# A change to a kernel

A Trainium2 kernel in raw Bass. Each change is traced through the code before it is run; then its result is given, and at the end why.

## The inputs

From the reference program:

~~~python
kernel_name = 'mk_seq_postln_d1_jaxref_r8_d3b959'
~~~

The reference program's inputs, by name, type and shape:

~~~text
L0_attn_x: float32 [16, 512, 128]
L0_attn_wq: float32 [128, 1024]
L0_attn_wk_down: float32 [128, 64]
L0_attn_wv_down: float32 [128, 64]
L0_attn_wk_up: float32 [32, 128]
L0_attn_wv_up: float32 [32, 128]
L0_attn_wo: float32 [1024, 128]
L0_ffn_w1_w: float32 [512, 128]
L0_ffn_w1_s: float32 [512]
L0_ffn_w2_w: float32 [512, 128]
L0_ffn_w2_s: float32 [512]
L0_ffn_h1_w: float32 [512, 512]
L0_ffn_h1_s: float32 [512]
L0_ffn_h2_w: float32 [512, 512]
L0_ffn_h2_s: float32 [512]
L0_ffn_w3_w: float32 [128, 512]
L0_ffn_w3_s: float32 [128]
~~~

## The kernel

This version passes the check below. Parts that the changes do not touch are left out, as marked.

~~~python
from contextlib import ExitStack
import concourse.bass as bass
from concourse import mybir
F32 = mybir.dt.float32
F32R = mybir.dt.float32r
I32 = mybir.dt.int32
ALU = mybir.AluOpType
ACT = mybir.ActivationFunctionType
AX_X = mybir.AxisListType.X
P = 128
LOWEST = -3.0e38
EPS = 1e-5
RSQRT_MAGIC = 0x5F3759DF
NEWTON = 3
class Count:
    def __init__(self, reg, mul=1, add=0):
        self.reg, self.mul, self.add = reg, mul, add
    def __add__(self, n):
        return Count(self.reg, self.mul, self.add + n)
    def __sub__(self, n):
        return self + -n
    def __mul__(self, n):
        return Count(self.reg, self.mul * n, self.add * n)
    __radd__, __rmul__ = __add__, __mul__
    def value(self):
        return (self.reg * self.mul if self.mul != 1 else self.reg) + self.add if self.add else self.reg * self.mul
def value(n):
    return n.value() if isinstance(n, Count) else n
def build_layer(nc, xT, wqT, wk_down, wv_down, wk_upT, wv_upT, wo, w1T, w1_s, w2T, w2_s, h1T, h1_s, h2T, h2_s, w3T,
                w3_s, out):
    NB, D, T = xT.shape
    HD, H, _ = wqT.shape
    L = wk_upT.shape[1]
    G = wk_down.shape[1] // L
    R = H // G
    F = w1T.shape[1]
    FC = F // P
    NI = T // P
    K3 = 3 * L
    K3M = K3 + 2
    SCALE = float(HD) ** -0.5
    PREP_MQ = 1 + 2 * 3 * G + 2
    PREP_WVO = PREP_MQ + H + 2 + G + 1
    PREP_RAW = PREP_WVO + 4 + 2 * FC + 2 + 2
    PREP_ALL = PREP_RAW + 4 + 3
    NM_STEPS = 2 + P // 32
    NEWTON_STEPS = 4 * NEWTON
    assert D == P and HD == P and FC == 2 * G and T == 512 and R * L == P and 2 * R * NI == 32 and G == 2 and NB % 2 == 0
    items = [(g, i, j) for g in range(G) for i in range(NI) for j in range(i + 1)]
    NK = len(items)
    units = [(g, i) for g in range(G) for i in range(NI)]
    NU = len(units)
# ... lines 53 to 55 left out
    NX = len(max_units)
    XG = NX // G
    NKG = NK // G
    max_at = [2, 1, 1, 1, 2, 1, 1, 1, 1, 1]
    NM_AT = 4
    OUT_AT, VAR_AT, Q_AT, X_AT = 2, 4, 5, 8
    XL = sum(max_at[NM_AT + 1:])
    assert len(max_at) == NKG and sum(max_at) == XG
    with ExitStack() as ctx:
        def sb(name, shape, dt=F32):
            return ctx.enter_context(nc.sbuf_tensor(name, shape, dt))
        def pb(name, shape=(P, 512)):
            return ctx.enter_context(nc.psum_tensor(name, list(shape), F32))
        def sem(name):
            return ctx.enter_context(nc.semaphore(name))
# ... lines 71 to 81 left out
        w1_hi, w1_lo = sb("w1_hi", [P, F], F32R), sb("w1_lo", [P, F], F32R)
        w2_hi, w2_lo = sb("w2_hi", [P, F], F32R), sb("w2_lo", [P, F], F32R)
        h1_hi, h1_lo = sb("h1_hi", [P, FC, F], F32R), sb("h1_lo", [P, FC, F], F32R)
        h2_hi, h2_lo = sb("h2_hi", [P, FC, F], F32R), sb("h2_lo", [P, FC, F], F32R)
        w3_hi, w3_lo = sb("w3_hi", [P, FC, P], F32R), sb("w3_lo", [P, FC, P], F32R)
        w3_mean = sb("w3_mean", [P, FC])
        s1h = sb("s1h", [P, FC])
        s12h = sb("s12h", [P, FC])
# ... lines 90 to 92 left out
        s3_row = sb("s3_row", [P, P])
        center_f = sb("center_f", [P, P])
        center = sb("center", [P, P], F32R)
        mean_of = sb("mean_of", [P, P])
        max_mask = sb("max_mask", [P, T])
        x_f = sb("x_f", [P, 2, T])
        x_hi = sb("x_hi", [P, 2, T], F32R)
        x_lo = sb("x_lo", [P, 2, T], F32R)
# ... lines 101 to 105 left out
        probs = sb("probs", [P, 4, T])
        rden = sb("rden", [L, 2, T])
        ys = sb("ys", [P, 2, G, T])
# ... lines 109 to 111 left out
        rc = sb("rc", [P, T])
        sq = sb("sq", [P, T])
        rstd = sb("rstd", [P, T])
        x1 = sb("x1", [P, NB * T])
        eps_col = sb("eps_col", [P, 1])
        exact = sb("exact", [1, 1], I32)
        gate = sb("gate", [P, NX + NU])
        tmp = sb("tmp", [P, 8, T])
        c_act = sb("c_act", [P, FC * T], F32R)
        a_hi = [qs[:, 0, c * T:(c + 1) * T] for c in range(FC)]
        a_lo = [qs[:, 0, (FC + c) * T:(FC + c + 1) * T] for c in range(FC)]
# ... lines 123 to 126 left out
        raw_lo = tmp[:, 0:4, :].rearrange("p a n -> p (a n)")
        raw_hi = tmp[:, 4:8, :].rearrange("p a n -> p (a n)")
        wq_raw = raw_lo[:, 0:H * P].rearrange("p (h d) -> p h d", h=H)
        wo_raw = raw_lo[:, H * P:2 * H * P].rearrange("p (h d) -> p h d", h=H)
        t_act = [tmp[:, n, :] for n in range(2)]
        u_act = [tmp[:, 2 + n, :] for n in range(2)]
        g_act = [tmp[:, 4 + n, :] for n in range(2)]
        y_out = [tmp[:, 6 + n, :] for n in range(2)]
        var_eps, var_half = rc, ys[:, 0, 0, :]
        newton_t, three_halves = rstd, ys[:, 0, 1, :]
        newton_y = sb("newton_y", [P, T])
        bank_a, bank_b = pb("bank_a"), pb("bank_b")
        bank_max = [pb("bank_max0"), pb("bank_max1")]
        bank_s = [pb("bank_s0"), pb("bank_s1")]
        bank_pv = [pb("bank_pv0"), pb("bank_pv1")]
        s_load = {n: sem(f"s_load_{n}") for n in ("attn", "small", "w123", "h1", "h2")}
        s_x = sem("s_x")
        s_x_again = sem("s_x_again")
        s_const = sem("s_const")
        s_prep_pe = sem("s_prep_pe")
        s_prep = sem("s_prep")
# ... lines 148 to 163 left out
        s_o, s_rc, s_sq, s_var = sem("s_o"), sem("s_rc"), sem("s_sq"), sem("s_var")
        s_lnv, s_rstd, s_x1 = sem("s_lnv"), sem("s_rstd"), sem("s_x1")
        f_x_hi, f_x_lo = sem("f_x_hi"), sem("f_x_lo")
        f_a, f_b, f_c, f_d = sem("f_a"), sem("f_b"), sem("f_c"), sem("f_d")
        f_t = sem("f_t")
        f_u, f_z, f_ah, f_al = sem("f_u"), sem("f_z"), sem("f_ah"), sem("f_al")
        f_bg, f_bl, f_cg, f_cl = sem("f_bg"), sem("f_bl"), sem("f_cg"), sem("f_cl")
        f_sq, f_var, f_v, f_g, f_n, f_y, f_store = sem("f_sq"), sem("f_var"), sem("f_v"), sem("f_g"), sem("f_n"), sem("f_y"), [sem("f_store0"), sem("f_store1")]
        def wait(eng, s, n):
            if not isinstance(n, int) or n > 0:
                eng.wait_ge(s, value(n))
        def batches(eng, body):
            body(0, 0, False, 2)
            body(1, 1, True, 2)
            with eng.Fori(2, NB - 3, 2) as reg:
                b = Count(reg)
                body(b, 0, True, 2)
                body(b + 1, 1, True, 2)
            body(NB - 2, 0, True, 1)
            body(NB - 1, 1, True, 0)
# ... lines 184 to 220 left out
        def mlp_order(left):
            a = [("a", c) for c in range(FC)] if left else []
            c = [("c", c) for c in range(FC)]
            return a[0:2] + c[0:1] + a[2:3] + c[1:2] + a[3:4] + c[2:]
        block = ctx.enter_context(nc.Block())
        @block.sync
        def _(sp):
            sp.dma_start(x_f[:, 0, :], xT[0]).then_inc(s_x, 16)
            sp.dma_start(wq_raw, wqT).then_inc(s_load["attn"], 16)
            sp.dma_start(wku_f[:], wk_upT).then_inc(s_load["attn"], 16)
            sp.dma_start(wk_f[:], wk_down).then_inc(s_load["attn"], 16)
            sp.dma_start(wv_f[:], wv_down).then_inc(s_load["attn"], 16)
            sp.dma_start(wo_raw, wo).then_inc(s_load["attn"], 16)
            for r in range(R):
                sp.dma_start(wvu_f[:, r, :], wv_upT).then_inc(s_load["attn"], 16)
            sp.dma_start(raw_hi[:, 0:F], w1T).then_inc(s_load["w123"], 16)
            sp.dma_start(raw_hi[:, F:2 * F], w2T).then_inc(s_load["w123"], 16)
            sp.dma_start(raw_hi[:, 2 * F:3 * F].rearrange("p (c n) -> p c n", c=FC), w3T).then_inc(s_load["w123"], 16)
            for dst, src in ((s1h, w1_s), (s2, w2_s), (sh1, h1_s), (sh2, h2_s)):
                sp.dma_start(dst[:], src).then_inc(s_load["small"], 16)
            sp.dma_start(s3_row[:], w3_s.partition_broadcast(P)).then_inc(s_load["small"], 16)
            def stack(n, par, g):
                dst = qs[:, par, g * R * T:(g + 1) * R * T].bitcast(F32).rearrange("p (i h t) -> p i h t", i=NI, h=R)
                for src, row, ready in ((q_hi, 0, s_q_hi), (q_lo, 2 * L, s_q_lo), (q_hi, L, s_q_hi)):
                    wait(sp, ready, G * n + g + 1)
                    view = src[:, g, :].bitcast(F32).rearrange("p (i t) -> p i t", i=NI)
                    for h in range(R):
                        sp.dma_start(dst[row:row + L, :, h, :], view[h * L:(h + 1) * L]).then_inc(s_qdma[g], 16)
            def stack_max(n, par, g):
                wait(sp, s_nm, NM_STEPS * (G * n + g + 1))
                for part in range(2):
                    dst = qs[K3 + part:K3 + part + 1, par, g * R * T:(g + 1) * R * T].bitcast(F32).rearrange(
                        "p (r t) -> p r t", t=P)
                    sp.dma_start(dst, nmT[part * R * NI:(part + 1) * R * NI, :].bitcast(F32)
                                 ).then_inc(s_mdma[g], 16)
            def load_x(n):
                wait(sp, s_v, n)
                sp.dma_start(x_f[:, 0, :], xT[value(n)]).then_inc(s_x, 16)
            stack(0, 0, 0)
            load_x(1)
            stack(0, 0, 1)
            stack_max(0, 0, 0)
            stack(1, 1, 0)
            sp.wait_ge(s_prep_pe, 2)
            sp.dma_start(raw_lo.rearrange("p (c n) -> p c n", c=FC), h1T).then_inc(s_load["h1"], 16)
            sp.wait_ge(s_prep, PREP_RAW)
            sp.dma_start(raw_hi.rearrange("p (c n) -> p c n", c=FC), h2T).then_inc(s_load["h2"], 16)
            def batch(b, par, before, left):
                if left == 2:
                    load_x(b + 2)
                wait(sp, s_o, b)
                sp.dma_start(x_f[:, 1, :], xT[value(b)]).then_inc(s_x_again, 16)
                stack_max(b, par, 1)
                if left:
                    stack(b + 1, 1 - par, 1)
                    stack_max(b + 1, 1 - par, 0)
                if left == 2:
                    stack(b + 2, par, 0)
            batches(sp, batch)
            def store(t, par, before, left):
                wait(sp, f_y, t + 1)
                sp.dma_start(out[value(t)], y_out[par]).then_inc(f_store[par], 16)
            batches(sp, store)
            for par in range(2):
                sp.wait_ge(f_store[par], 16 * (NB // 2 + 1))
        @block.gpsimd
        def _(pool):
            nc.gpsimd.memset(mean_of[:], 1.0 / P).then_inc(s_const, 1)
            nc.gpsimd.memset(center_f[:], -1.0 / P).then_inc(s_const, 1)
            pool.wait_ge(s_const, 2)
            nc.gpsimd.affine_select(out=center_f[:], in_=center_f[:], compare_op=ALU.not_equal, fill=1.0 - 1.0 / P,
                                    base=0, pattern=[[-1, P]], channel_multiplier=1).then_inc(s_const, 1)
            nc.gpsimd.memset(max_mask[:], 0.0).then_inc(s_const, 1)
            pool.wait_ge(s_const, 4)
            tri = max_mask[:, T - P:T]
            nc.gpsimd.affine_select(out=tri, in_=tri, compare_op=ALU.is_ge, fill=LOWEST,
                                    base=0, pattern=[[-1, P]], channel_multiplier=1).then_inc(s_const, 1)
            nc.gpsimd.memset(vs[:, :, :, :, L:2 * L].rearrange("p a i g l -> p (a i g) l"), 1.0).then_inc(s_const, 1)
            pool.wait_ge(s_const, 6)
            nc.gpsimd.memset(ks[K3:K3M, :, :, :].rearrange("p a g t -> p (a g t)").bitcast(F32),
                             1.0).then_inc(s_const, 1)
            def batch(b, par, before, left):
                for u, (g, i) in enumerate(units):
                    k = items.index((g, i, i))
                    wait(pool, s_exp, NK * b + k + 1)
                    nc.gpsimd.tensor_tensor(gate[:, NX + u:NX + u + 1], mean_of[:, 0:1], mean_of[:, 0:1], ALU.mult)
                    tile = probs[:, k % 4, :]
                    nc.gpsimd.affine_select(out=tile, in_=tile, compare_op=ALU.is_ge, fill=0.0, base=0,
                                            pattern=[[0, R], [1, P]], channel_multiplier=-1).then_inc(s_diag, 1)
            batches(pool, batch)
            pool.wait_ge(s_o, NB)
            nc.gpsimd.memset(three_halves, 1.5).then_inc(s_const, 1)
            def tile(t, par, before, left):
                y, v, h = newton_y[:], newton_t[:], var_half
                wait(pool, f_g, 2 * t + 2)
                for n in range(NEWTON):
                    for m, (dst, a, b, op) in enumerate(((v, y, y, ALU.mult), (v, v, h, ALU.mult),
                                                         (v, v, three_halves, ALU.add), (y, v, y, ALU.mult))):
                        wait(pool, f_n, NEWTON_STEPS * t + 4 * n + m)
                        nc.gpsimd.tensor_tensor(dst, a, b, op).then_inc(f_n, 1)
            pool.wait_ge(s_const, 8)
            batches(pool, tile)
        @block.tensor
        def _(pe):
            mm = nc.tensor.matmul
            def three(dst, w_hi, w_lo, m_hi, m_lo, start=True, stop=True):
                mm(dst, w_hi, m_hi, start=start, stop=False)
                mm(dst, w_lo, m_hi, start=False, stop=False)
                return mm(dst, w_hi, m_lo, start=False, stop=stop)
# ... lines 330 to 400 left out
            def batch(b, par, before, left):
                for what, k in steps(before, left):
                    if what == "v":
                        v_proj(b + 1)
                    elif what == "o":
                        out_proj(b - 1, 1 - par, left)
                    elif what == "st":
                        scores(b, par, k)
                    elif what == "pv":
                        g, i, j = items[k]
                        u = units.index((g, i))
                        if j == 0:
                            wait(pe, s_y, NU * b + u - 1)
                        if j == i:
                            wait(pe, s_diag, NU * b + u + 1)
                        else:
                            wait(pe, s_exp, NK * b + k + 1)
                        mm(bank_pv[u % 2][0:2 * L, :], vs[:, par, j, g, :], probs[:, k % 4, :],
                           start=(j == 0), stop=(j == i)).then_inc(s_pv, 1)
                    elif what == "q":
                        q_proj(b + k // G, k % G)
                    elif what == "k":
                        k_proj(b + k // G, k % G, before)
                    elif what == "var":
                        var(b - 1)
                    elif what == "mx":
                        if k < NX:
                            max_unit(b, par, k)
                        else:
                            max_unit(b + 1, 1 - par, k - NX)
# ... lines 431 to 441 left out
            def var(n):
                wait(pe, s_rc, n + 1)
                wait(pe, s_sq, n + 1)
                mm(bank_b[:], mean_of[:], sq[:], start=True, stop=True).then_inc(s_var, 1)
            batches(pe, batch)
            out_proj(NB - 1, (NB - 1) % 2)
            var(NB - 1)
            bank_d, bank_v = bank_a, bank_b
            bank_z = [bank_max, bank_s]
            pe.wait_ge(s_prep, PREP_ALL)
            pe.wait_ge(s_lnv, NB)
            def layer_a(t, par, c):
                if c == 0:
                    wait(pe, f_x_lo, t + 1)
                if c >= 2 or not (isinstance(t, int) and t == 0):
                    wait(pe, f_z, FC * t + c - 1)
                w = slice(c * P, (c + 1) * P)
                three(bank_z[c % 2][0][:], w1_hi[:, w], w1_lo[:, w], x_hi[:, par, :],
                      x_lo[:, par, :]).then_inc(f_a, 1)
                three(bank_z[c % 2][1][:], w2_hi[:, w], w2_lo[:, w], x_hi[:, par, :],
                      x_lo[:, par, :]).then_inc(f_a, 1)
            def layer_h(t, c, w_hi, w_lo, in_hi, in_lo, s_in, s_free, s_done):
                s_free(t, c)
                w = slice(c * P, (c + 1) * P)
                for kc in range(FC):
                    if c == 0:
                        wait(pe, s_in, FC * t + kc + 1)
                    last = three(bank_pv[c % 2][:], w_hi[:, kc, w], w_lo[:, kc, w], in_hi[kc], in_lo[kc],
                                 start=(kc == 0), stop=(kc == FC - 1))
                last.then_inc(s_done, 1)
            def layer_b(t, c):
                def free(t, c):
                    wait(pe, f_cg, FC * t) if c < 2 else wait(pe, f_bg, FC * t + c - 1)
                layer_h(t, c, h1_hi, h1_lo, a_hi, a_lo, f_al, free, f_b)
            def layer_c(t, c):
                def free(t, c):
                    wait(pe, f_bg, FC * (t + 1)) if c < 2 else wait(pe, f_cg, FC * t + c - 1)
                layer_h(t, c, h2_hi, h2_lo, b_hi, b_lo, f_bl, free, f_c)
            def layer_d(t, par):
                wait(pe, f_y, t)
                mm(bank_d[:], center[:], x_hi[:, par, :], start=True, stop=False)
                mm(bank_d[:], center[:], x_lo[:, par, :], start=False, stop=False)
                for kc in range(FC):
                    wait(pe, f_cl, FC * t + kc + 1)
                    last = three(bank_d[:], w3_hi[:, kc, :], w3_lo[:, kc, :], c_hi[kc], c_lo[kc],
                                 start=False, stop=(kc == FC - 1))
                last.then_inc(f_d, 1)
            def f_variance(t):
                wait(pe, f_sq, t + 1)
                wait(pe, f_v, 2 * t)
                mm(bank_v[:], mean_of[:], sq[:], start=True, stop=True).then_inc(f_var, 1)
            flag = pe.value_load(exact[0:1, 0:1], min_val=0, max_val=1)
            def tile(t, par, before, left):
                layer_b(t, 0)
                layer_b(t, 1)
                if before:
                    layer_d(t - 1, 1 - par)
                layer_b(t, 2)
                layer_b(t, 3)
                if before:
                    f_variance(t - 1)
                for layer, c in mlp_order(left):
                    layer_a(t + 1, 1 - par, c) if layer == "a" else layer_c(t, c)
            def mlp():
                for c in range(FC):
                    layer_a(0, 0, c)
                batches(pe, tile)
                layer_d(NB - 1, (NB - 1) % 2)
                f_variance(NB - 1)
            with pe.If(flag > 0):
                mlp()
            with pe.Else():
                mlp()
        @block.scalar
        def _(act):
            A = nc.scalar.activation
            nc.scalar.preload_act_table_set("natural_log_exp_and_others")
            act.wait_ge(s_prep_pe, 1)
            A(mq_f[:], bank_a[:, 0:H * L], ACT.Copy, scale=SCALE).then_inc(s_ln, 1)
            def q_evac(n, g):
# ... lines 522 to 541 left out
            def batch(b, par, before, left):
                for what, k in steps(before, left):
                    if what == "o":
                        first_norm_a(b - 1)
                    elif what == "st":
                        exponentials(b, k)
                    elif what == "den":
                        denominator(b, k)
                    elif what == "q":
                        q_evac(b + k // G, k % G)
                    elif what == "k":
                        k_evac(b + k // G, par if k // G == 2 else 1 - par, k % G)
                    elif what == "var":
                        first_norm_b(b - 1)
# ... lines 556 to 577 left out
            def a_chunk(t, c):
                n = FC * t + c + 1
                wait(act, f_a, 2 * n)
                wait(act, f_u, n - 2)
                A(t_act[c % 2], (bank_max, bank_s)[c % 2][0][:], ACT.Tanh, scale=s1h[:, c:c + 1]).then_inc(f_t, 1)
            def a_round(t, c):
                n = FC * t + c + 1
                wait(act, f_z, n)
                wait(act, f_b, FC * t)
                A(a_hi[c], u_act[c % 2], ACT.Copy).then_inc(f_ah, 1)
            def gelu(t, c, s_in, scale, hi, s_next, s_used, used, s_done):
                wait(act, s_in, FC * t + c + 1)
                wait(act, s_used, used)
                A(g_act[c % 2], bank_pv[c % 2][:], ACT.Gelu, scale=scale[:, c:c + 1])
                wait(act, s_next[0], s_next[1])
                A(hi[c], bank_pv[c % 2][:], ACT.Gelu, scale=scale[:, c:c + 1]).then_inc(s_done, 1)
            def b_chunk(t, c):
                s_used, used = (f_cl, FC * (t - 1) + c + 3) if c < 2 else (f_bl, FC * t + c - 1)
                gelu(t, c, f_b, sh1, b_hi, (f_c, FC * t), s_used, used, f_bg)
            def c_chunk(t, c):
                s_used, used = (f_bl, FC * t + c + 3) if c < 2 else (f_cl, FC * t + c - 1)
                gelu(t, c, f_c, sh2, c_hi, (f_d, t), s_used, used, f_cg)
            def square(t):
                wait(act, f_d, t + 1)
                wait(act, f_var, t)
                A(sq[:], bank_a[:], ACT.Square).then_inc(f_sq, 1)
            def half_variance(t):
                wait(act, f_var, t + 1)
                wait(act, f_y, t)
                A(var_eps[:], bank_b[:], ACT.Copy, bias=EPS).then_inc(f_v, 1)
                A(var_half, bank_b[:], ACT.Copy, bias=-0.5 * EPS, scale=-0.5).then_inc(f_v, 1)
            nc.scalar.preload_act_table_set("gelu_and_others")
            act.wait_ge(s_prep, PREP_ALL)
            for c in range(FC):
                a_chunk(0, c)
                a_round(0, c)
            def act_step(t, layer, c):
                if layer == "a":
                    a_chunk(t + 1, c)
                    if c:
                        a_round(t + 1, c - 1)
                    if c == FC - 1:
                        a_round(t + 1, c)
                else:
                    c_chunk(t, c)
            def tile(t, par, before, left):
                b_chunk(t, 0)
                b_chunk(t, 1)
                if before:
                    square(t - 1)
                b_chunk(t, 2)
                b_chunk(t, 3)
                if before:
                    half_variance(t - 1)
                for layer, c in mlp_order(left):
                    act_step(t, layer, c)
            batches(act, tile)
            square(NB - 1)
            half_variance(NB - 1)
        @block.vector
        def _(dve):
            V = nc.vector
            count = [0]
            def prep(ins):
                count[0] += 1
                ins.then_inc(s_prep, 1)
                dve.wait_ge(s_prep, count[0])
            def split_weight(hi, lo, raw):
                prep(V.tensor_copy(hi, raw))
                prep(V.tensor_tensor(lo, raw, hi.bitcast(F32), ALU.subtract))
            def split_x(n):
                wait(dve, s_x, 16 * (n + 1))
                wait(dve, s_k, G * n)
                V.tensor_copy(x_hi[:, 0, :], x_f[:, 0, :]).then_inc(s_x_hi, 1)
                wait(dve, s_x_hi, n + 1)
                V.tensor_tensor(x_lo[:, 0, :], x_f[:, 0, :], x_hi[:, 0, :].bitcast(F32),
                                ALU.subtract).then_inc(s_x_lo, 1)
# ... lines 655 to 679 left out
            def v_evac(n, par):
                wait(dve, s_v, n + 1)
                wait(dve, s_pv, NK * (n - 1))
                V.tensor_copy(vs[:, par, :, :, 0:L].rearrange("p i g l -> p (i g) l"),
                              bank_a[:, 0:NI * G * L].rearrange("p (a l) -> p a l", l=L)).then_inc(s_v_out, 1)
# ... lines 685 to 692 left out
            def max_unit(n, x):
                wait(dve, s_sx, NX * n + x + 1)
                V.memset(gate[:, x:x + 1], 0.0)
                for m, (g, i, h) in enumerate(max_units[x]):
                    width = (i + 1) * P
                    scores = bank_max[x % 2][:, m * 256:m * 256 + width]
                    at = g * NI * R + i * R + h
                    last = V.tensor_tensor_reduce(scores, scores, max_mask[:, T - width:T], 1.0, LOWEST, ALU.add,
                                                  ALU.max, mx[:, at:at + 1])
                last.then_inc(s_mx, 1)
# ... lines 703 to 726 left out
            minus_max(0, 0)
            for x in range(XG, XG + XL):
                max_unit(0, x)
            dve.wait_ge(s_load["w123"], 48)
            split_weight(w1_hi[:], w1_lo[:], raw_hi[:, 0:F])
            split_weight(w2_hi[:], w2_lo[:], raw_hi[:, F:2 * F])
            dve.wait_ge(s_load["small"], 80)
            w3 = raw_hi[:, 2 * F:3 * F].rearrange("p (c n) -> p c n", c=FC)
            for c in range(FC):
                prep(V.tensor_tensor(w3[:, c, :], w3[:, c, :], s3_row[:], ALU.mult))
            prep(V.tensor_reduce(w3_mean[:], w3, AX_X, ALU.add))
            prep(V.tensor_scalar(w3_mean[:], w3_mean[:], 1.0 / P, None, ALU.mult))
            for c in range(FC):
                prep(V.tensor_scalar(w3[:, c, :], w3[:, c, :], w3_mean[:, c:c + 1], None, ALU.subtract))
            split_weight(w3_hi[:].rearrange("p c n -> p (c n)"), w3_lo[:].rearrange("p c n -> p (c n)"),
                         raw_hi[:, 2 * F:3 * F])
            assert count[0] == PREP_RAW
            def batch(b, par, before, left):
                for what, k in steps(before, left):
                    if what == "v":
                        v_evac(b + 1, 1 - par)
                    elif what == "x":
                        split_x(b + 2)
                    elif what == "q":
                        q_evac(b + k // G, k % G)
                    elif what == "k":
                        k_evac(b + k // G, par if k // G == 2 else 1 - par, k % G)
                    elif what == "var":
                        first_norm(b - 1)
                    elif what == "mx":
                        max_unit(b, k) if k < NX else max_unit(b + 1, k - NX)
                    elif what == "nm":
                        minus_max(b, k) if k < G else minus_max(b + 1, 0)
                    elif what == "y":
                        normalise(b, k, par)
# ... lines 762 to 772 left out
            def first_norm(n):
                wait(dve, s_rstd, n + 1)
                V.tensor_tensor(x1[:, bass.ds(value(n * T), T)], rc[:], rstd[:], ALU.mult).then_inc(s_x1, 1)
            batches(dve, batch)
            normalise(NB, -1, 0)
            dve.wait_ge(s_load["h1"], 16)
            split_weight(h1_hi[:].rearrange("p c n -> p (c n)"), h1_lo[:].rearrange("p c n -> p (c n)"), raw_lo)
            dve.wait_ge(s_load["h2"], 16)
            split_weight(h2_hi[:].rearrange("p c n -> p (c n)"), h2_lo[:].rearrange("p c n -> p (c n)"), raw_hi)
            prep(V.tensor_scalar(s1h[:], s1h[:], 0.5, None, ALU.mult))
            prep(V.tensor_tensor(s12h[:], s1h[:], s2[:], ALU.mult))
            prep(V.memset(exact[:], 0))
            assert count[0] == PREP_ALL
            first_norm(NB - 1)
            def split_x1(t, par):
                wait(dve, f_d, t - 1)
                if isinstance(t, int) and t == 0:
                    dve.wait_ge(s_x1, NB)
                    dve.wait_ge(s_o, NB)
                source = x1[:, bass.ds(value(t * T), T)]
                V.tensor_copy(x_hi[:, par, :], source).then_inc(f_x_hi, 1)
                wait(dve, f_x_hi, t + 1)
                V.tensor_tensor(x_lo[:, par, :], source, x_hi[:, par, :].bitcast(F32), ALU.subtract).then_inc(f_x_lo, 1)
            def a_chunk(t, c):
                z1, z2 = (bank_max, bank_s)[c % 2]
                n = FC * t + c + 1
                wait(dve, f_t, n)
                wait(dve, f_al, n - 2)
                V.scalar_tensor_tensor(u_act[c % 2], t_act[c % 2], 1.0, z1[:], ALU.add, ALU.mult).then_inc(f_u, 1)
                wait(dve, f_u, n)
                V.scalar_tensor_tensor(u_act[c % 2], z2[:], s12h[:, c:c + 1], u_act[c % 2], ALU.mult,
                                       ALU.mult).then_inc(f_z, 1)
            def a_rest(t, c):
                wait(dve, f_ah, FC * t + c + 1)
                V.tensor_tensor(a_lo[c], u_act[c % 2], a_hi[c].bitcast(F32), ALU.subtract).then_inc(f_al, 1)
            def b_chunk(t, c):
                wait(dve, f_bg, FC * t + c + 1)
                V.tensor_tensor(b_lo[c], g_act[c % 2], b_hi[c].bitcast(F32), ALU.subtract).then_inc(f_bl, 1)
            def c_chunk(t, c):
                wait(dve, f_cg, FC * t + c + 1)
                V.tensor_tensor(c_lo[c], g_act[c % 2], c_hi[c].bitcast(F32), ALU.subtract).then_inc(f_cl, 1)
            def guess(t):
                wait(dve, f_v, 2 * t + 2)
                bits = newton_y[:].bitcast(I32)
                V.tensor_scalar(bits, var_eps[:].bitcast(I32), 1, None, ALU.logical_shift_right).then_inc(f_g, 1)
                wait(dve, f_g, 2 * t + 1)
                V.tensor_scalar(bits, bits, -1.0, float(RSQRT_MAGIC), ALU.mult, ALU.add).then_inc(f_g, 1)
            def second_norm(t, par):
                wait(dve, f_n, NEWTON_STEPS * (t + 1))
                wait(dve, f_store[par], 8 * (t - par) + 16)
                V.tensor_tensor(y_out[par], bank_a[:], newton_y[:], ALU.mult).then_inc(f_y, 1)
            for par in range(2):
                V.memset(gate[:, par:par + 1], 0.0).then_inc(f_store[par], 16)
            split_x1(0, 0)
            for c in range(FC):
                a_chunk(0, c)
                a_rest(0, c)
            def tile(t, par, before, left):
                b_chunk(t, 0)
                b_chunk(t, 1)
                if left:
                    split_x1(t + 1, 1 - par)
                b_chunk(t, 2)
                b_chunk(t, 3)
                if before:
                    guess(t - 1)
                for layer, c in mlp_order(left):
                    if layer == "a":
                        a_chunk(t + 1, c)
                        if c:
                            a_rest(t + 1, c - 1)
                        if c == FC - 1:
                            a_rest(t + 1, c)
                    else:
                        c_chunk(t, c)
                if before:
                    second_norm(t - 1, 1 - par)
            batches(dve, tile)
            guess(NB - 1)
            second_norm(NB - 1, (NB - 1) % 2)
def kernel(**inputs):
    import numpy as np
    import concourse.bacc as bacc
    from concourse.bass_utils import run_bass_kernel_spmd
    a = {n: np.asarray(v) for n, v in inputs.items()}
    NB, T, D = a["L0_attn_x"].shape
    HD = a["L0_attn_wk_up"].shape[1]
    H = a["L0_attn_wq"].shape[1] // HD
    F = a["L0_ffn_w1_w"].shape[0]
    FC = F // P
    def columns(s):
        return s.reshape(FC, P).T
    def wide(w):
        return w.T.reshape(w.shape[1] // P, P, w.shape[0]).transpose(1, 0, 2)
# ... lines 867 to 887 left out
    args = {n: nc.dram_tensor(f"{n}_dram", v.shape, F32, kind="ExternalInput").ap() for n, v in laid.items()}
    args["out"] = nc.dram_tensor("out_dram", (NB, D, T), F32, kind="ExternalOutput").ap()
# ... lines 890 to 893 left out
~~~

## The check

Each version is built for the chip and then run in the instruction-level simulator with its race detector on. The run must end, and the outputs must be finite and agree with the reference within bounds. A version can fail by a data race, a semaphore race, a deadlock, NaN or inf, wrong values, a read of memory that it has not written, or a refusal by the build. The simulator fills memory that was never written with NaN and refuses most reads of bytes that still belong to an earlier tile. The race detector takes semaphore waits and drains, with what follows from them, as order. Queue order serves between TensorE's matmuls and transposes, except in the row-tile case below; on another engine it does not order a compute instruction's write after an earlier compute instruction's read, whatever the distance. It also counts as data races, when nothing orders them, two engines on one PSUM bank and 32-partition quadrant, reads included; two matmuls from different row tiles of one tiling mode into one bank and quadrant; and two Pool instructions in which different Q7 cores both read or both write the same 16 partitions, the cores being counted from each operand's start partition. A wait on an engine's compute instruction covers its earlier compute instructions. Most reads of SBUF or PSUM bytes last written under another tensor's name are refused, padding included.

## Change 1, to the kernel above

~~~diff
--- before.py
+++ after.py
@@ -42,7 +42,8 @@
     PREP_MQ = 1 + 2 * 3 * G + 2
     PREP_WVO = PREP_MQ + H + 2 + G + 1
     PREP_RAW = PREP_WVO + 4 + 2 * FC + 2 + 2
-    PREP_ALL = PREP_RAW + 4 + 3
+    PREP_WIDE = PREP_RAW + 4 * FC + 2 + 2 * FC + 2
+    PREP_ALL = PREP_WIDE + 2 + 1
     NM_STEPS = 2 + P // 32
     NEWTON_STEPS = 4 * NEWTON
     assert D == P and HD == P and FC == 2 * G and T == 512 and R * L == P and 2 * R * NI == 32 and G == 2 and NB % 2 == 0
@@ -94,6 +95,7 @@
         center_f = sb("center_f", [P, P])
         center = sb("center", [P, P], F32R)
         mean_of = sb("mean_of", [P, P])
+        unit_128 = sb("unit_128", [P, P])
         max_mask = sb("max_mask", [P, T])
         x_f = sb("x_f", [P, 2, T])
         x_hi = sb("x_hi", [P, 2, T], F32R)
@@ -114,7 +116,6 @@
         rstd = sb("rstd", [P, T])
         x1 = sb("x1", [P, NB * T])
         eps_col = sb("eps_col", [P, 1])
-        exact = sb("exact", [1, 1], I32)
         gate = sb("gate", [P, NX + NU])
         tmp = sb("tmp", [P, 8, T])
         c_act = sb("c_act", [P, FC * T], F32R)
@@ -129,12 +130,15 @@
         wq_raw = raw_lo[:, 0:H * P].rearrange("p (h d) -> p h d", h=H)
         wo_raw = raw_lo[:, H * P:2 * H * P].rearrange("p (h d) -> p h d", h=H)
         t_act = [tmp[:, n, :] for n in range(2)]
-        u_act = [tmp[:, 2 + n, :] for n in range(2)]
+        u_act = [probs[:, c, :] for c in range(FC)]
         g_act = [tmp[:, 4 + n, :] for n in range(2)]
         y_out = [tmp[:, 6 + n, :] for n in range(2)]
-        var_eps, var_half = rc, ys[:, 0, 0, :]
-        newton_t, three_halves = rstd, ys[:, 0, 1, :]
-        newton_y = sb("newton_y", [P, T])
+        var_eps, var_half = sb("var_eps", [P, NI]), sb("var_half", [P, NI])
+        newton_y, newton_t, three_halves = sb("newton_y", [P, NI]), sb("newton_t", [P, NI]), sb("three_halves", [P, NI])
+        diag = rc
+        low_parts = sb("low_parts", [P, 2 + 2 * FC])
+        has_low = sb("has_low", [P, 1])
+        inexact = sb("inexact", [1, 1], I32)
         bank_a, bank_b = pb("bank_a"), pb("bank_b")
         bank_max = [pb("bank_max0"), pb("bank_max1")]
         bank_s = [pb("bank_s0"), pb("bank_s1")]
@@ -168,7 +172,9 @@
         f_t = sem("f_t")
         f_u, f_z, f_ah, f_al = sem("f_u"), sem("f_z"), sem("f_ah"), sem("f_al")
         f_bg, f_bl, f_cg, f_cl = sem("f_bg"), sem("f_bl"), sem("f_cg"), sem("f_cl")
-        f_sq, f_var, f_v, f_g, f_n, f_y, f_store = sem("f_sq"), sem("f_var"), sem("f_v"), sem("f_g"), sem("f_n"), sem("f_y"), [sem("f_store0"), sem("f_store1")]
+        f_sq, f_var, f_v, f_g, f_n = sem("f_sq"), sem("f_var"), sem("f_v"), sem("f_g"), sem("f_n")
+        f_i, f_w, f_r, f_y = sem("f_i"), sem("f_w"), sem("f_r"), sem("f_y")
+        f_store = [sem("f_store0"), sem("f_store1")]
         def wait(eng, s, n):
             if not isinstance(n, int) or n > 0:
                 eng.wait_ge(s, value(n))
@@ -263,14 +269,15 @@
             stack(1, 1, 0)
             sp.wait_ge(s_prep_pe, 2)
             sp.dma_start(raw_lo.rearrange("p (c n) -> p c n", c=FC), h1T).then_inc(s_load["h1"], 16)
-            sp.wait_ge(s_prep, PREP_RAW)
-            sp.dma_start(raw_hi.rearrange("p (c n) -> p c n", c=FC), h2T).then_inc(s_load["h2"], 16)
             def batch(b, par, before, left):
                 if left == 2:
                     load_x(b + 2)
                 wait(sp, s_o, b)
                 sp.dma_start(x_f[:, 1, :], xT[value(b)]).then_inc(s_x_again, 16)
                 stack_max(b, par, 1)
+                if isinstance(b, int) and b == 1:
+                    sp.wait_ge(s_prep, PREP_RAW)
+                    sp.dma_start(raw_hi.rearrange("p (c n) -> p c n", c=FC), h2T).then_inc(s_load["h2"], 16)
                 if left:
                     stack(b + 1, 1 - par, 1)
                     stack_max(b + 1, 1 - par, 0)
@@ -299,6 +306,12 @@
             pool.wait_ge(s_const, 6)
             nc.gpsimd.memset(ks[K3:K3M, :, :, :].rearrange("p a g t -> p (a g t)").bitcast(F32),
                              1.0).then_inc(s_const, 1)
+            pool.wait_ge(s_const, 7)
+            nc.gpsimd.memset(unit_128[:], 0.0).then_inc(s_const, 1)
+            pool.wait_ge(s_const, 8)
+            nc.gpsimd.affine_select(out=unit_128[:], in_=unit_128[:], compare_op=ALU.not_equal, fill=float(P),
+                                    base=0, pattern=[[-1, P]], channel_multiplier=1).then_inc(s_const, 1)
+            nc.gpsimd.memset(three_halves[:], 1.5).then_inc(s_const, 1)
             def batch(b, par, before, left):
                 for u, (g, i) in enumerate(units):
                     k = items.index((g, i, i))
@@ -308,18 +321,29 @@
                     nc.gpsimd.affine_select(out=tile, in_=tile, compare_op=ALU.is_ge, fill=0.0, base=0,
                                             pattern=[[0, R], [1, P]], channel_multiplier=-1).then_inc(s_diag, 1)
             batches(pool, batch)
-            pool.wait_ge(s_o, NB)
-            nc.gpsimd.memset(three_halves, 1.5).then_inc(s_const, 1)
+            def newton(t, n):
+                y, v, h = newton_y[:], newton_t[:], var_half[:]
+                if n == 0:
+                    wait(pool, f_g, 2 * t + 2)
+                for m, (dst, a, b, op) in enumerate(((v, y, y, ALU.mult), (v, v, h, ALU.mult),
+                                                     (v, v, three_halves[:], ALU.add), (y, v, y, ALU.mult))):
+                    wait(pool, f_n, NEWTON_STEPS * t + 4 * n + m)
+                    nc.gpsimd.tensor_tensor(dst, a, b, op).then_inc(f_n, 1)
+            def a_rest(t, c):
+                wait(pool, f_ah, FC * t + c + 1)
+                nc.gpsimd.tensor_tensor(a_lo[c], u_act[c], a_hi[c].bitcast(F32), ALU.subtract).then_inc(f_al, 1)
+            pool.wait_ge(s_const, 10)
+            for c in range(FC):
+                a_rest(0, c)
             def tile(t, par, before, left):
-                y, v, h = newton_y[:], newton_t[:], var_half
-                wait(pool, f_g, 2 * t + 2)
-                for n in range(NEWTON):
-                    for m, (dst, a, b, op) in enumerate(((v, y, y, ALU.mult), (v, v, h, ALU.mult),
-                                                         (v, v, three_halves, ALU.add), (y, v, y, ALU.mult))):
-                        wait(pool, f_n, NEWTON_STEPS * t + 4 * n + m)
-                        nc.gpsimd.tensor_tensor(dst, a, b, op).then_inc(f_n, 1)
-            pool.wait_ge(s_const, 8)
+                for n in range(FC):
+                    if before and n < NEWTON:
+                        newton(t - 1, n)
+                    if left:
+                        a_rest(t + 1, n)
             batches(pool, tile)
+            for n in range(NEWTON):
+                newton(NB - 1, n)
         @block.tensor
         def _(pe):
             mm = nc.tensor.matmul
@@ -448,17 +472,26 @@
             var(NB - 1)
             bank_d, bank_v = bank_a, bank_b
             bank_z = [bank_max, bank_s]
+            pe.wait_ge(s_prep, PREP_WIDE)
+            mm(bank_a[0:1, 0:1], has_low[:], mean_of[:, 0:1], start=True, stop=True).then_inc(s_prep_pe, 1)
+            pe.wait_ge(s_lnv, NB)
             pe.wait_ge(s_prep, PREP_ALL)
-            pe.wait_ge(s_lnv, NB)
+            some_low = pe.value_load(inexact[0:1, 0:1], min_val=0, max_val=1)
+            exact_weights = [False]
+            def layer(dst, w_hi, w_lo, m_hi, m_lo, start=True, stop=True):
+                if exact_weights[0]:
+                    mm(dst, w_hi, m_hi, start=start, stop=False)
+                    return mm(dst, w_hi, m_lo, start=False, stop=stop)
+                return three(dst, w_hi, w_lo, m_hi, m_lo, start=start, stop=stop)
             def layer_a(t, par, c):
                 if c == 0:
                     wait(pe, f_x_lo, t + 1)
                 if c >= 2 or not (isinstance(t, int) and t == 0):
                     wait(pe, f_z, FC * t + c - 1)
                 w = slice(c * P, (c + 1) * P)
-                three(bank_z[c % 2][0][:], w1_hi[:, w], w1_lo[:, w], x_hi[:, par, :],
+                layer(bank_z[c % 2][0][:], w1_hi[:, w], w1_lo[:, w], x_hi[:, par, :],
                       x_lo[:, par, :]).then_inc(f_a, 1)
-                three(bank_z[c % 2][1][:], w2_hi[:, w], w2_lo[:, w], x_hi[:, par, :],
+                layer(bank_z[c % 2][1][:], w2_hi[:, w], w2_lo[:, w], x_hi[:, par, :],
                       x_lo[:, par, :]).then_inc(f_a, 1)
             def layer_h(t, c, w_hi, w_lo, in_hi, in_lo, s_in, s_free, s_done):
                 s_free(t, c)
@@ -466,7 +499,7 @@
                 for kc in range(FC):
                     if c == 0:
                         wait(pe, s_in, FC * t + kc + 1)
-                    last = three(bank_pv[c % 2][:], w_hi[:, kc, w], w_lo[:, kc, w], in_hi[kc], in_lo[kc],
+                    last = layer(bank_pv[c % 2][:], w_hi[:, kc, w], w_lo[:, kc, w], in_hi[kc], in_lo[kc],
                                  start=(kc == 0), stop=(kc == FC - 1))
                 last.then_inc(s_done, 1)
             def layer_b(t, c):
@@ -488,9 +521,13 @@
                 last.then_inc(f_d, 1)
             def f_variance(t):
                 wait(pe, f_sq, t + 1)
-                wait(pe, f_v, 2 * t)
-                mm(bank_v[:], mean_of[:], sq[:], start=True, stop=True).then_inc(f_var, 1)
-            flag = pe.value_load(exact[0:1, 0:1], min_val=0, max_val=1)
+                wait(pe, f_r, t)
+                for j in range(NI):
+                    last = mm(bank_v[:, j:j + 1], sq[:, j * P:(j + 1) * P], mean_of[:, 0:1], start=True, stop=True)
+                last.then_inc(f_var, 1)
+            def f_spread(t):
+                wait(pe, f_i, t + 1)
+                mm(bank_v[:], mean_of[:], diag[:], start=True, stop=True).then_inc(f_w, 1)
             def tile(t, par, before, left):
                 layer_b(t, 0)
                 layer_b(t, 1)
@@ -500,17 +537,21 @@
                 layer_b(t, 3)
                 if before:
                     f_variance(t - 1)
-                for layer, c in mlp_order(left):
-                    layer_a(t + 1, 1 - par, c) if layer == "a" else layer_c(t, c)
+                for what, c in mlp_order(left):
+                    layer_a(t + 1, 1 - par, c) if what == "a" else layer_c(t, c)
+                if before:
+                    f_spread(t - 1)
             def mlp():
                 for c in range(FC):
                     layer_a(0, 0, c)
                 batches(pe, tile)
                 layer_d(NB - 1, (NB - 1) % 2)
                 f_variance(NB - 1)
-            with pe.If(flag > 0):
+                f_spread(NB - 1)
+            with pe.If(some_low > 0):
                 mlp()
             with pe.Else():
+                exact_weights[0] = True
                 mlp()
         @block.scalar
         def _(act):
@@ -584,7 +625,7 @@
                 n = FC * t + c + 1
                 wait(act, f_z, n)
                 wait(act, f_b, FC * t)
-                A(a_hi[c], u_act[c % 2], ACT.Copy).then_inc(f_ah, 1)
+                A(a_hi[c], u_act[c], ACT.Copy).then_inc(f_ah, 1)
             def gelu(t, c, s_in, scale, hi, s_next, s_used, used, s_done):
                 wait(act, s_in, FC * t + c + 1)
                 wait(act, s_used, used)
@@ -601,11 +642,10 @@
                 wait(act, f_d, t + 1)
                 wait(act, f_var, t)
                 A(sq[:], bank_a[:], ACT.Square).then_inc(f_sq, 1)
-            def half_variance(t):
-                wait(act, f_var, t + 1)
+            def rstd_evac(t):
+                wait(act, f_w, t + 1)
                 wait(act, f_y, t)
-                A(var_eps[:], bank_b[:], ACT.Copy, bias=EPS).then_inc(f_v, 1)
-                A(var_half, bank_b[:], ACT.Copy, bias=-0.5 * EPS, scale=-0.5).then_inc(f_v, 1)
+                A(rstd[:], bank_b[:], ACT.Copy).then_inc(f_r, 1)
             nc.scalar.preload_act_table_set("gelu_and_others")
             act.wait_ge(s_prep, PREP_ALL)
             for c in range(FC):
@@ -627,13 +667,13 @@
                     square(t - 1)
                 b_chunk(t, 2)
                 b_chunk(t, 3)
-                if before:
-                    half_variance(t - 1)
                 for layer, c in mlp_order(left):
                     act_step(t, layer, c)
+                if before:
+                    rstd_evac(t - 1)
             batches(act, tile)
             square(NB - 1)
-            half_variance(NB - 1)
+            rstd_evac(NB - 1)
         @block.vector
         def _(dve):
             V = nc.vector
@@ -727,23 +767,48 @@
             minus_max(0, 0)
             for x in range(XG, XG + XL):
                 max_unit(0, x)
-            dve.wait_ge(s_load["w123"], 48)
-            split_weight(w1_hi[:], w1_lo[:], raw_hi[:, 0:F])
-            split_weight(w2_hi[:], w2_lo[:], raw_hi[:, F:2 * F])
-            dve.wait_ge(s_load["small"], 80)
             w3 = raw_hi[:, 2 * F:3 * F].rearrange("p (c n) -> p c n", c=FC)
-            for c in range(FC):
-                prep(V.tensor_tensor(w3[:, c, :], w3[:, c, :], s3_row[:], ALU.mult))
-            prep(V.tensor_reduce(w3_mean[:], w3, AX_X, ALU.add))
-            prep(V.tensor_scalar(w3_mean[:], w3_mean[:], 1.0 / P, None, ALU.mult))
-            for c in range(FC):
-                prep(V.tensor_scalar(w3[:, c, :], w3[:, c, :], w3_mean[:, c:c + 1], None, ALU.subtract))
-            split_weight(w3_hi[:].rearrange("p c n -> p (c n)"), w3_lo[:].rearrange("p c n -> p (c n)"),
-                         raw_hi[:, 2 * F:3 * F])
-            assert count[0] == PREP_RAW
+            def mlp_weights(b, k):
+                if b == 0 and k == 2:
+                    dve.wait_ge(s_load["w123"], 48)
+                    dve.wait_ge(s_load["small"], 80)
+                    split_weight(w1_hi[:], w1_lo[:], raw_hi[:, 0:F])
+                if b == 0 and k == 4:
+                    split_weight(w2_hi[:], w2_lo[:], raw_hi[:, F:2 * F])
+                if b == 0 and k == 6:
+                    for c in range(FC):
+                        prep(V.tensor_tensor(w3[:, c, :], w3[:, c, :], s3_row[:], ALU.mult))
+                if b == 0 and k == 7:
+                    prep(V.tensor_reduce(w3_mean[:], w3, AX_X, ALU.add))
+                    prep(V.tensor_scalar(w3_mean[:], w3_mean[:], 1.0 / P, None, ALU.mult))
+                if b == 0 and k == 8:
+                    for c in range(FC):
+                        prep(V.tensor_scalar(w3[:, c, :], w3[:, c, :], w3_mean[:, c:c + 1], None, ALU.subtract))
+                if b == 0 and k == 10:
+                    split_weight(w3_hi[:].rearrange("p c n -> p (c n)"), w3_lo[:].rearrange("p c n -> p (c n)"),
+                                 raw_hi[:, 2 * F:3 * F])
+                    assert count[0] == PREP_RAW
+                if b == 0 and k in (12, 14, 16, 18):
+                    c = (k - 12) // 2
+                    dve.wait_ge(s_load["h1"], 16)
+                    split_weight(h1_hi[:, c, :], h1_lo[:, c, :], raw_lo[:, c * F:(c + 1) * F])
+                if b == 1 and k in (13, 15, 17, 19):
+                    c = (k - 13) // 2
+                    dve.wait_ge(s_load["h2"], 16)
+                    split_weight(h2_hi[:, c, :], h2_lo[:, c, :], raw_hi[:, c * F:(c + 1) * F])
+                if b == 1 and k in (2, 3):
+                    lo = (w1_lo, w2_lo)[k - 2]
+                    prep(V.tensor_reduce(low_parts[:, k - 2:k - 1], lo[:].bitcast(F32), AX_X, ALU.max,
+                                         apply_absolute_value=True))
+                if b == 1 and k in (4, 6, 8, 10):
+                    c = (k - 4) // 2
+                    prep(V.tensor_reduce(low_parts[:, 2 + c:3 + c], h1_lo[:, c, :].bitcast(F32), AX_X, ALU.max,
+                                         apply_absolute_value=True))
             def batch(b, par, before, left):
                 for what, k in steps(before, left):
-                    if what == "v":
+                    if what == "pv" and isinstance(b, int):
+                        mlp_weights(b, k)
+                    elif what == "v":
                         v_evac(b + 1, 1 - par)
                     elif what == "x":
                         split_x(b + 2)
@@ -775,13 +840,17 @@
                 V.tensor_tensor(x1[:, bass.ds(value(n * T), T)], rc[:], rstd[:], ALU.mult).then_inc(s_x1, 1)
             batches(dve, batch)
             normalise(NB, -1, 0)
-            dve.wait_ge(s_load["h1"], 16)
-            split_weight(h1_hi[:].rearrange("p c n -> p (c n)"), h1_lo[:].rearrange("p c n -> p (c n)"), raw_lo)
-            dve.wait_ge(s_load["h2"], 16)
-            split_weight(h2_hi[:].rearrange("p c n -> p (c n)"), h2_lo[:].rearrange("p c n -> p (c n)"), raw_hi)
+            assert count[0] == PREP_RAW + 4 * FC + 2 + FC
+            for c in range(FC):
+                prep(V.tensor_reduce(low_parts[:, 2 + FC + c:3 + FC + c], h2_lo[:, c, :].bitcast(F32), AX_X, ALU.max,
+                                     apply_absolute_value=True))
+            prep(V.tensor_reduce(has_low[:], low_parts[:], AX_X, ALU.max))
+            prep(V.tensor_scalar(has_low[:], has_low[:], 0.0, None, ALU.is_gt))
+            assert count[0] == PREP_WIDE
             prep(V.tensor_scalar(s1h[:], s1h[:], 0.5, None, ALU.mult))
             prep(V.tensor_tensor(s12h[:], s1h[:], s2[:], ALU.mult))
-            prep(V.memset(exact[:], 0))
+            dve.wait_ge(s_prep_pe, 3)
+            prep(V.tensor_scalar(inexact[:], bank_a[0:1, 0:1], 0.0, None, ALU.is_gt))
             assert count[0] == PREP_ALL
             first_norm(NB - 1)
             def split_x1(t, par):
@@ -797,14 +866,11 @@
                 z1, z2 = (bank_max, bank_s)[c % 2]
                 n = FC * t + c + 1
                 wait(dve, f_t, n)
-                wait(dve, f_al, n - 2)
-                V.scalar_tensor_tensor(u_act[c % 2], t_act[c % 2], 1.0, z1[:], ALU.add, ALU.mult).then_inc(f_u, 1)
+                wait(dve, f_al, n - FC)
+                V.scalar_tensor_tensor(u_act[c], t_act[c % 2], 1.0, z1[:], ALU.add, ALU.mult).then_inc(f_u, 1)
                 wait(dve, f_u, n)
-                V.scalar_tensor_tensor(u_act[c % 2], z2[:], s12h[:, c:c + 1], u_act[c % 2], ALU.mult,
+                V.scalar_tensor_tensor(u_act[c], z2[:], s12h[:, c:c + 1], u_act[c], ALU.mult,
                                        ALU.mult).then_inc(f_z, 1)
-            def a_rest(t, c):
-                wait(dve, f_ah, FC * t + c + 1)
-                V.tensor_tensor(a_lo[c], u_act[c % 2], a_hi[c].bitcast(F32), ALU.subtract).then_inc(f_al, 1)
             def b_chunk(t, c):
                 wait(dve, f_bg, FC * t + c + 1)
                 V.tensor_tensor(b_lo[c], g_act[c % 2], b_hi[c].bitcast(F32), ALU.subtract).then_inc(f_bl, 1)
@@ -812,21 +878,31 @@
                 wait(dve, f_cg, FC * t + c + 1)
                 V.tensor_tensor(c_lo[c], g_act[c % 2], c_hi[c].bitcast(F32), ALU.subtract).then_inc(f_cl, 1)
             def guess(t):
-                wait(dve, f_v, 2 * t + 2)
+                wait(dve, f_var, t + 1)
+                wait(dve, f_n, NEWTON_STEPS * t)
+                V.tensor_scalar(var_eps[:], bank_b[:, 0:NI], EPS, None, ALU.add).then_inc(f_v, 1)
+                wait(dve, f_v, 2 * t + 1)
+                V.tensor_scalar(var_half[:], var_eps[:], -0.5, None, ALU.mult).then_inc(f_v, 1)
                 bits = newton_y[:].bitcast(I32)
                 V.tensor_scalar(bits, var_eps[:].bitcast(I32), 1, None, ALU.logical_shift_right).then_inc(f_g, 1)
                 wait(dve, f_g, 2 * t + 1)
+                wait(dve, f_v, 2 * t + 2)
                 V.tensor_scalar(bits, bits, -1.0, float(RSQRT_MAGIC), ALU.mult, ALU.add).then_inc(f_g, 1)
+            def on_diagonals(t):
+                wait(dve, f_n, NEWTON_STEPS * (t + 1))
+                for j in range(NI):
+                    last = V.tensor_scalar(diag[:, j * P:(j + 1) * P], unit_128[:], newton_y[:, j:j + 1], None,
+                                           ALU.mult)
+                last.then_inc(f_i, 1)
             def second_norm(t, par):
-                wait(dve, f_n, NEWTON_STEPS * (t + 1))
+                wait(dve, f_r, t + 1)
                 wait(dve, f_store[par], 8 * (t - par) + 16)
-                V.tensor_tensor(y_out[par], bank_a[:], newton_y[:], ALU.mult).then_inc(f_y, 1)
+                V.tensor_tensor(y_out[par], bank_a[:], rstd[:], ALU.mult).then_inc(f_y, 1)
             for par in range(2):
                 V.memset(gate[:, par:par + 1], 0.0).then_inc(f_store[par], 16)
             split_x1(0, 0)
             for c in range(FC):
                 a_chunk(0, c)
-                a_rest(0, c)
             def tile(t, par, before, left):
                 b_chunk(t, 0)
                 b_chunk(t, 1)
@@ -836,19 +912,15 @@
                 b_chunk(t, 3)
                 if before:
                     guess(t - 1)
-                for layer, c in mlp_order(left):
-                    if layer == "a":
-                        a_chunk(t + 1, c)
-                        if c:
-                            a_rest(t + 1, c - 1)
-                        if c == FC - 1:
-                            a_rest(t + 1, c)
-                    else:
-                        c_chunk(t, c)
+                for what, c in mlp_order(left):
+                    a_chunk(t + 1, c) if what == "a" else c_chunk(t, c)
+                    if before and (what, c) == ("c", 1):
+                        on_diagonals(t - 1)
                 if before:
                     second_norm(t - 1, 1 - par)
             batches(dve, tile)
             guess(NB - 1)
+            on_diagonals(NB - 1)
             second_norm(NB - 1, (NB - 1) % 2)
 def kernel(**inputs):
     import numpy as np
~~~

### Trace

1. Hunks in order.
   - PREP counts gain PREP_WIDE, and `unit_128` is added.
   - `exact` goes; `inexact`, `has_low` and `low_parts` arrive.
   - `u_act` moves to four `probs` slots. The Newton buffers shrink to [P, NI], and `diag = rc`.
   - Semaphores `f_i`, `f_w`, `f_r` are added.
   - SP issues the h2 load inside batch 1.
   - Pool builds `unit_128` and `three_halves`, and takes over `a_rest` and per-step `newton`.
   - PE gets a weight-flag matmul into `bank_a`, two-matmul layers in Else, a column variance in `bank_b`, and `f_spread`.
   - ACT replaces `half_variance` by `rstd_evac`.
   - DVE spreads weight preparation over the pv steps, adds the low reductions, and changes `guess`, `on_diagonals` and `second_norm`.

2. Preparation counts, FC=4. Up to k=10 of batch 0: 2 + 2 + 4 + 2 + 4 + 2 = 16, and PREP_RAW adds 4 + 8 + 2 + 2 = 16. h1 gives 8, h2 gives 8, the low reductions of batch 1 give 2 + 4, so the assert's 16 + 2 + 4 = 22 holds. Then 4 + 2 make 28 = PREP_WIDE minus PREP_RAW, and three more reach PREP_ALL. NK is 20, so every k named lies in 0..19. The `steps` body is left out; the asserts would catch a missing k.

3. Can SP and DVE block each other over h1 and h2? DVE waits for h1 at b=0, k=12. SP issues h1 before its batches, after `stack(1, 1, 0)` and `s_prep_pe` 2. Since SP's batch b stacks (b+2, group 0), the (1, 0) projection belongs to the prologue by the printed pattern. h2 is waited for at b=1, k=13. SP reaches it after `load_x(3)`, `s_o` 1 and `stack_max(1, par, 1)`. That last DMA feeds group 1's scores, which start with k=10, so its conditions must precede k=13. PREP_RAW was reached in batch 0. No cycle shows.

4. Is `raw_hi` overwritten while still read? The h2 DMA waits for PREP_RAW, the increment of the last w3 subtraction, and every `prep` waits for its own increment. w3 is read in place at k=6..10, before that. `raw_lo` keeps its old wait `s_prep_pe` 2.

5. Flag matmul: `has_low` [P,1] by `mean_of[:, 0:1]` gives the sum of flags over 128, positive exactly when some lo is nonzero. Its target is `bank_a`. ACT's reads there are covered by `s_rc` and `s_sq` NB in `var(NB - 1)`; DVE's by PREP_WIDE, issued after all batches. DVE then waits for `s_prep_pe` 3; the first two increments lie in omitted PE lines, with 2 waited on by SP. ACT needs PREP_ALL only after the attention code, so PE's `s_rc` wait is not circular on the printed part. PE loads `inexact` after PREP_ALL, and `layer_d` writes `bank_a` after that too.

6. Branch sense: `some_low > 0` traces `mlp()` with `exact_weights[0]` False, thus three products. Else drops only w_lo products, which are zero there. w3 keeps `three`. Columns 0, 1, 2..5, 6..9 of `low_parts` are all written before the final reduction. The lines agree in value.

7. Pool constants: `s_const` runs 7 (ks), 8 (`unit_128` zero), 9 (select), 10 (`three_halves`). The ks memset starts at partition 96, so its core numbering differs from a 128-partition write; `pool.wait_ge(s_const, 7)` separates them. The select waits for 8, the later code for 10. DVE reads `unit_128` only after `f_n`, which covers earlier Pool work.

8. `u_act[c] = probs[:, c, :]`. First DVE write waits for `f_t` 1, which follows `f_a`, which follows every pv matmul on PE; Pool's selects were seen through `s_diag`. Reuse: for tile 1, c=0, n=5, DVE waits for `f_al` 1; for tile t it is FC·(t−1)+c+1, exactly `a_rest(t-1, c)`. That read follows `f_ah`, so ACT's read is covered as well. Pool's write to `a_lo[c]` follows `a_round`, which waited for `f_b` FC·t, so earlier layer_b reads are over. `a_hi` overwrites are ordered through `f_z` and the same `f_al`. Operands are SBUF only, legal for Pool as the Trainium skill's GPSIMD engine page requires; an F32R output on Pool is not addressed by it.

9. Could interleaving Newton with `a_rest` deadlock? Pool in tile t: newton 0, rest 0, newton 1, rest 1, newton 2, rest 2, rest 3. DVE's `on_diagonals(t-1)` comes after a0, a1, c0, a2, c1 and needs rest 1. ACT issues `a_round(t+1, 1)` after `a_chunk(t+1, 2)`, fed by DVE chunk 1 and PE layer_a 2, all ahead of that point. With left=0 the order still contains ("c", 1). Final tail: guess, newton, diagonals, spread, rstd, norm form a line.

10. Variance: for j=0..3, out[p, j] is the mean over k of sq[k, jP+p]. Each `start=True` clears bank bits but, as the Trainium skill's PSUM page says, not data, and the columns are disjoint. `guess` reads after `f_var` t+1. `f_spread` overwrites after `f_i`, which covers that read; ACT reads after `f_w`; the next variance waits for `f_r` t. No two engines meet in `bank_b`. In `bank_a`, `second_norm` waits for `f_r` t+1, behind ACT's `square(t)`.

11. Spread: diag holds 128·y[p, j] on the diagonal, `mean_of` carries 1/128, so every partition gets y of token jP+q. Correct scale.

12. Same-engine write after read: does `guess(t)` overwrite `newton_y` read by `on_diagonals(t-1)`? `second_norm(t-1)` waited for `f_r` t, reached through `f_i` and `f_w`, so that read is ordered. `var_eps` and `var_half` are covered by `f_n` 12t. `diag` first overwrites rc after `s_x1` NB in `split_x1`; later ones follow `f_w` through `f_r`. `rstd` is rewritten after `f_y` t, and first after `first_norm` by way of `f_i`.

13. Removing the prologue preparation also removes its self-waits between prologue maxima and batch 0. `max_unit` and `normalise` are partly omitted; steady batches have no such waits either, but the first batch's skipped zero waits cannot be checked here.

14. Weighing: no printed line yields a fault. Riskiest is DVE rewriting `newton_y` behind its own diagonal reads, closed by `wait(dve, f_r, t + 1)` in `second_norm`. Remaining doubt lies in hidden prologue ordering and Pool's F32R output. The forecast is a pass.

Verdict before the run: it passes the check (chance of passing: 77 in 100).

### Result

The version passed the check.

## Why change 1 passed

A near version failed with a data race:

~~~text
RaceCondition: Serialization hazard (Pool instruction with Q7 core 0 writing SBUF partitions 96-111 then Pool instruction with Q7 core 6 writing SBUF partitions 96-111): the earlier instruction is Pool instruction #12 and engine Pool is only synchronized with Pool instructions through #11 when the current instruction issues; two Q7 cores both reading, or both writing, the same 16 SBUF partitions at the same time can corrupt data and hang the Pool engine (seen on trn2 hardware). Make the Pool engine wait for the earlier instruction's completion before it issues the current one.
Earlier instruction:
[cut]
~~~

From that version to this one:

~~~diff
--- before.py
+++ after.py
@@ -307,4 +307,5 @@
             nc.gpsimd.memset(ks[K3:K3M, :, :, :].rearrange("p a g t -> p (a g t)").bitcast(F32),
                              1.0).then_inc(s_const, 1)
+            pool.wait_ge(s_const, 7)
             nc.gpsimd.memset(unit_128[:], 0.0).then_inc(s_const, 1)
             pool.wait_ge(s_const, 8)
~~~

The risky place is the start of the Pool stream. `ks[K3:K3M, :, :, :]` starts at partition `K3 = 3 * L`, which is 96: `NI` is 4, so `2 * R * NI == 32` makes `R` 4 and `R * L == P` makes `L` 32. The message names 96-111. The Q7 cores are counted from the operand's start partition, so core 0 writes that memset's two partitions. The added `nc.gpsimd.memset(unit_128[:], 0.0)` starts at partition 0, so there core 6 writes partitions 96-111.

The buffers differ, but the 16 partitions are the same and the cores are not. The checker's stated rule, repeated in the message, counts this as a race. The GPSIMD skill page supports its basis: consecutive Pool instructions are no barrier between the cores.

`pool.wait_ge(s_const, 7)` keeps it right. The increments before it are mean_of 1, center_f 2, select 3, max_mask 4, select 5, vs 6, ks 7, so the wait covers the ks memset. The near version lacked only this line, and its message has Pool synchronized only through #11 while #12, core 0's write, is still open when core 6's write issues. That these are the two memsets follows from the lines that differ.

The neighbour before ks is covered by `pool.wait_ge(s_const, 6)`. The other added Pool operands start at partition 0, so their core maps agree. The message calls the hazard one seen on trn2 hardware; this kernel on a chip is not run.

The trace in hindsight. The forecast was right. Step 7 decided it: it named the ks memset's start at 96, the different core numbering and the wait on 7 that separates the writes. Step 14 ranked the `newton_y` rewrite as riskiest instead, which the near run does not support. Step 3 inferred the prologue projection from a pattern, step 5 leaned on omitted PE increments, and step 13 left the first batch's ordering open, since `steps`, `normalise` and part of the prologue are not printed. The pass settles these for the checker, and also the doubt over an F32R output of a Pool `tensor_tensor`, for build and simulator only.

To carry over. When a Pool instruction is added next to one whose operand starts at another partition, count the Q7 cores from each start, even for unrelated buffers, and look for a completion wait or a drain between the two wherever different cores both read or both write the same 16 partitions.
